# A change to a kernel

A Trainium2 kernel in raw Bass. Each change is traced through the code before it is run; then its result is given, and at the end why.

## The inputs

The reference program's inputs, by name, type and shape:

~~~text
x: float32 [32, 128, 512]
ctx_512: float32 [32, 128, 128]
g_xattn: float32 [1]
g_ffn: float32 [1]
L0_ffn_Wg1: float32 [8, 512]
L0_ffn_Wg2: float32 [8, 8]
L0_ffn_Wup: float32 [8, 256, 512]
L0_ffn_bup: float32 [8, 256]
L0_ffn_Wdown: float32 [8, 512, 256]
L0_ffn_bdown: float32 [8, 512]
~~~

## The kernel

This version passes the check below. Parts that the changes do not touch are left out, as marked.

~~~python
import concourse.bass as bass
from concourse import mybir
from contextlib import ExitStack
F32 = mybir.dt.float32
F32R = mybir.dt.float32r
BF16 = mybir.dt.bfloat16
I32 = mybir.dt.int32
U32 = mybir.dt.uint32
ALU = mybir.AluOpType
ACT = mybir.ActivationFunctionType
X_AXIS = mybir.AxisListType.X
P = 128
B, S, D = 32, 128, 512
KV, G, HD = 8, 4, 16
H = KV * G
E, HE = 8, 256
DC, HC = D // P, HE // P
PARTS = 6
QROWS = PARTS * HD
# ... lines 20 to 23 left out
REGION = P + B * S
TILES = 2 * B * S // P + E - 1
ROWS = E * REGION
WCHUNK = 512
WCOLS = E * (DC * HE + HC * D)
DOWN0 = E * DC * HE
EPS = 1e-5
# ... lines 31 to 38 stand in the diff
    return not isinstance(b, int) or 0 <= b < n
def turned(k, b):
# ... lines 41 to 43 left out
def wait(eng, sem, value):
    if not isinstance(value, int) or value > 0:
        eng.wait_ge(sem, value)
def pipeline(eng, step, steps, first, last, unroll):
    for s in range(first):
        step(s, s % unroll)
    with eng.Fori(0, (last - first) // unroll) as i:
        for u in range(unroll):
            step(i * unroll + (first + u), (first + u) % unroll)
    for s in range(last, steps):
        step(s, s % unroll)
def tile_pipeline(eng, step):
    first, unroll = 8, 16
    last = first + (TILES - first) // unroll * unroll
    for s in range(first):
        step(s, s % unroll, s == 0)
    with eng.Fori(0, (last - first) // unroll) as i:
        for u in range(unroll):
            step(i * unroll + (first + u), u, u == 0)
# ... lines 63 to 83 stand in the diff
        gates = sb("gates", [P, 2], F32)
        gates_raw = sb("gates_raw", [P, 2], F32)
        p12 = ExitStack()
# ... lines 87 to 93 stand in the diff
        c_in = [sb(f"c_in{i}", [P, P], F32, p1) for i in range(2)]
        q_nat = [sb(f"q_nat{i}", [P, H * 4 * HD], BF16, p1) for i in range(2)]
# ... lines 96 to 101 left out
        x_res = [sb(f"x_res{i}", [P, D], F32, p1) for i in range(2)]
        z_t = sb("z_t", [P, D], F32, p1)
# ... lines 104 to 107 left out
        before = sb("before", [P, P], BF16, p1)
# ... lines 109 to 116 left out
        mv_o = sb("mv_o", [P, 2], F32, p1)
        ve_o = sb("ve_o", [P, 1], F32, p1)
        rs_o = sb("rs_o", [P, 1], F32, p1)
        minus_half = sb("minus_half", [P, 1], F32, p1)
        eps = sb("eps", [P, 1], F32, p1)
        rden = sb("rden", [P, G * 4], F32, p1)
        th_sb = sb("th_sb", [E, S], F32, p1)
# ... lines 124 to 130 stand in the diff
        pos = sb("pos", [P, E], F32, p1)
# ... lines 132 to 145 stand in the diff
        t_sb = [sb(f"t_sb{i}", [P, HE], F32, p2) for i in range(2)]
# ... lines 147 to 153 stand in the diff
        row0 = sb("row0", [P, E], F32, p2)
        past = sb("past", [P, TILES * E], F32, p2)
        pastw = sb("pastw", [P, TILES * E], F32, p2)
        tile_e = sb("tile_e", [P, TILES], F32, p2)
        tile_r = sb("tile_r", [P, TILES], F32, p2)
        tab_e = sb("tab_e", [P, TILES], I32, p2)
        tab_r = sb("tab_r", [P, TILES], I32, p2)
        upto = sb("upto", [P, E * E], F32, p2)
        upton = sb("upton", [P, E * E], F32, p2)
# ... lines 163 to 180 stand in the diff
        const_dma = sem("const_dma")
        gate_ready = sem("gate_ready")
# ... lines 183 to 197 left out
        rden_done, att_done, res_done = (sem(n) for n in ("rden_done", "att_done", "res_done"))
        res_stored = [sem(f"res_stored{i}") for i in range(2)]
# ... lines 200 to 226 stand in the diff
        def ring2(b, p, per=16):
# ... lines 228 to 239 stand in the diff
                b, p = s - O_LOAD, (u - O_LOAD) % 2
                if valid(b):
                    wait(sp, q_lo, b - 1)
                    sp.dma_start(x_in[p][:, :], x_d[bass.ds(b, 1), :, :].rearrange("a s d -> (a s) d")).then_inc(x_loaded[p], 16)
# ... lines 244 to 250 left out
                if valid(b):
                    max_rows(b, p, 1)
                    wait(sp, z_done, b - 1)
                    wait(sp, res_stored[p], ring2(b - 2, p))
                    sp.dma_start(x_res[p][:, :], x_d[bass.ds(b, 1), :, :].rearrange("a s d -> (a s) d")).then_inc(res_loaded[p], 16)
                b, p = s - O_S, (u - O_S) % 2
                if valid(b):
# ... lines 258 to 269 stand in the diff
                sp.dma_start(dst[QROWS:QROWS + MROWS, MHALF * half:MHALF * (half + 1), :],
                             mt_sb[half][:, :]).then_inc(mrow[half], 16)
            pipeline(sp, step, STEPS, LOOP0, B, RING)
            for p in range(2):
                sp.wait_ge(res_stored[p], ring2(B - 2 + p, p))
            sp.drain().then_inc(phase1_over, 1)
            sp.wait_ge(phase1_over, 4)
            sp.wait_ge(scatter_over, 1)
# ... lines 278 to 319 stand in the diff
            def hold(i, n):
                wait(pool, held[i], n)
                g.tensor_tensor(tock[:, i:i + 1], tick[:, :], tick[:, :], ALU.mult).then_inc(held[i], 1)
            g.memset(ident_f[:, :], 0.0).then_inc(const_ready, 1)
            g.memset(ident_b[:, :], 0.0).then_inc(const_ready, 1)
            g.memset(before[:, :], 0.0).then_inc(const_ready, 1)
            g.memset(ones_b[:, :], 1.0).then_inc(const_ready, 1)
# ... lines 327 to 333 stand in the diff
                g.memset(nm_parts[i][:, :], 1.0).then_inc(const_ready, 1)
            g.iota(ebase[:, :], [[REGION, E]], base=P, channel_multiplier=0,
                   allow_small_or_imprecise_dtypes=True).then_inc(const_ready, 1)
            g.iota(run[:, :], [[REGION, E]], base=P, channel_multiplier=0,
                   allow_small_or_imprecise_dtypes=True).then_inc(const_ready, 1)
            g.iota(iota_t[:, :], [[1, TILES]], base=0, channel_multiplier=0,
# ... lines 340 to 346 stand in the diff
            g.affine_select(out=before[:, :], in_=before[:, :], compare_op=ALU.is_ge, fill=1.0, base=0,
                            pattern=[[-1, P]], channel_multiplier=1).then_inc(const_ready, 1)
            last = g.memset(v_aug[0][:, :].rearrange("p (k c) -> p k c", c=32)[:, :, HD:HD + 1], 1.0)
            for i in range(1, RING):
                last = g.memset(v_aug[i][:, :].rearrange("p (k c) -> p k c", c=32)[:, :, HD:HD + 1], 1.0)
            last.then_inc(const_ready, 1)
            def step(s, u):
                b0 = s - O_LOAD
                b1, p1_ = s - O_NORM, (u - O_NORM) % 2
                b5, p5_, q5 = s - O_OUT, (u - O_OUT) % 2, (u - O_OUT) % RING
                b8, q8 = s - O_SLOT, (u - O_SLOT) % RING
# ... lines 358 to 380 left out
                if valid(b1):
                    pool.wait_ge(k_mid, b1 + 1)
                    g.tensor_tensor(kn[:, :, 0, :], rem, kn[:, :, 1, :], ALU.subtract).then_inc(k_lo, 1)
                    pool.wait_ge(q_hi, b1 + 1)
                    g.tensor_tensor(xv, xv, qn[:, :, 1, :], ALU.subtract).then_inc(q_rem, 1)
# ... lines 386 to 392 stand in the diff
                if valid(b0):
                    pool.wait_ge(n_mv, b0 + 1)
                    wait(pool, n_done, b0)
                    g.tensor_tensor(ve_n[:, :], mv_n[:, 1:2], eps[:, :], ALU.add).then_inc(n_ve, 1)
                    pool.wait_ge(n_ve, b0 + 1)
                    g.tensor_tensor(rs_n[:, :], ve_n[:, :], minus_half[:, :], ALU.pow).then_inc(n_rs, 1)
                if valid(b5):
                    pool.wait_ge(o_mv, b5 + 1)
                    g.tensor_tensor(ve_o[:, :], mv_o[:, 1:2], eps[:, :], ALU.add).then_inc(o_ve, 1)
                    pool.wait_ge(o_ve, b5 + 1)
                    g.tensor_tensor(rs_o[:, :], ve_o[:, :], minus_half[:, :], ALU.pow).then_inc(o_rs, 1)
            pipeline(pool, step, STEPS, LOOP0, B, RING)
# ... lines 405 to 428 stand in the diff
            act.dma_start(gates_raw[:, 0:1], gx_d.rearrange("(a n) -> a n", a=1).to_broadcast([P, 1])).then_inc(const_dma, 16)
            act.dma_start(gates_raw[:, 1:2], gf_d.rearrange("(a n) -> a n", a=1).to_broadcast([P, 1])).then_inc(const_dma, 16)
# ... lines 431 to 437 stand in the diff
                b1, p1_, r1 = s - O_NORM, (u - O_NORM) % 2, (u - O_NORM) % RING
                b2, p2_ = s - O_QT, (u - O_QT) % 2
                b4 = s - O_ST
                b5 = s - O_OUT
                b6 = s - O_GATE
                for k in range(KV):
                    if valid(b4):
# ... lines 445 to 450 left out
                        a.activation(probs[:, k * G * S:(k + 1) * G * S], st_ps[k % 2][:, :], ACT.Exp,
                                     scale=HD ** -0.5).then_inc(exp_done, 1)
# ... lines 453 to 456 left out
                    if k not in TURN_DVE and valid(b2):
                        act.wait_ge(qt_done, b2 * KV + k + 1)
                        wait(act, st_done, (b2 - 2) * KV + k + 1)
                        a.activation(kq[p2_][0:QROWS, k * KQ:(k + 1) * KQ],
                                     qt_ps[k % 2][:, :].bitcast(BF16)[0:QROWS, 0:KQ], ACT.Copy).then_inc(qt_act, 1)
                    if k == 1 and valid(b5):
                        act.wait_ge(pv_done, 2 * b5 + 2)
# ... lines 464 to 471 stand in the diff
                    if k == 0 and valid(b1):
                        act.wait_ge(c_loaded[p1_], ring2(b1, p1_))
                        wait(act, qt_done, (b1 - 1) * KV)
                        kn = k_nat[p1_][:, :].rearrange("p (k j d) -> p k j d", j=PARTS, d=HD)
# ... lines 476 to 491 left out
                    if k == 6 and valid(b1):
                        wait(act, pv_done, 2 * (b1 - 3))
                        a.activation(v_aug[r1][:, :].rearrange("p (k c) -> p k c", c=32)[:, :, 0:HD],
                                     c_in[p1_][:, :].rearrange("p (k d) -> p k d", d=HD), ACT.Copy,
                                     scale=gates[:, 0:1]).then_inc(v_done, 1)
                    if k == 7 and valid(s):
# ... lines 498 to 529 stand in the diff
                          .rearrange("p (k c) -> p k c", c=G + 1)[:, :, 1:] for j in range(MROWS))
                cnt = 2 * b + half + 1
                if n == 0:
                    wait(dve, mt_done, cnt - 2)
# ... lines 534 to 542 left out
            def weights_sum(b, grp):
                o = bank_b[:, :].rearrange("p (g k c) -> p g k c", g=G, c=32)
                dve.wait_ge(on_done, 2 * b + grp + 1)
                v.reciprocal(rden[:, :].rearrange("p (g k) -> p g k", g=G), o[:, :, :, HD]).then_inc(rden_done, 1)
            def attend(b, q, grp):
# ... lines 548 to 556 stand in the diff
            def step(s, u):
                b0, p0_ = s - O_LOAD, (u - O_LOAD) % 2
                b1, p1_ = s - O_NORM, (u - O_NORM) % 2
                b2, p2_ = s - O_QT, (u - O_QT) % 2
                b3, p3_ = s - O_S, (u - O_S) % 2
# ... lines 562 to 568 stand in the diff
                        n = b3 * KV + k
                        dve.wait_ge(s_done, n + 1)
                        v.tensor_reduce(nmax[p3_][:, k * G:(k + 1) * G],
                                        s_ps[k % 2][:, :].rearrange("p (g t) -> p g t", g=G),
# ... lines 573 to 578 left out
                    if k == 0:
                        if valid(b7):
                            dve.wait_ge(lg_copied, b7 + 1)
                        if valid(b4):
# ... lines 583 to 589 stand in the diff
                        if valid(b8):
                            dve.wait_ge(pos_done, b8 + 1)
                            v.tensor_tensor_reduce(out=junk[:, 0:E], in0=m1[p8_][:, :], in1=pos[:, :], scale=1.0,
                                                   scalar=0.0, op0=ALU.mult, op1=ALU.add,
                                                   accum_out=slot_f[:, 0:1]).then_inc(slot_done, 1)
                            v.tensor_tensor_reduce(out=junk[:, E:2 * E], in0=m2[p8_][:, :], in1=pos[:, :], scale=1.0,
                                                   scalar=0.0, op0=ALU.mult, op1=ALU.add,
                                                   accum_out=slot_f[:, 1:2]).then_inc(slot_done, 1)
                    if k == 1:
                        if valid(b5):
                            weights_sum(b5, 0)
# ... lines 601 to 613 stand in the diff
                            dve.wait_ge(n_rs, b1 + 1)
                            v.tensor_scalar(x_in[p1_][:, :], x_in[p1_][:, :], mv_n[:, 0:1], rs_n[:, :], ALU.subtract,
# ... lines 616 to 631 stand in the diff
                    if k == 4:
# ... lines 633 to 679 left out
            def then(ins):
                step_of(ins)
                dve.wait_ge(tab_step, link[0])
# ... lines 683 to 696 left out
            pv_ = past[:, :].rearrange("p (t e) -> p t e", e=E)
            pw_ = pastw[:, :].rearrange("p (t e) -> p t e", e=E)
# ... lines 699 to 702 left out
            step_of(v.tensor_scalar(live[:, :], tile_e[:, :], float(E), None, ALU.is_lt))
            then(v.tensor_reduce(tile_r[:, :], pw_, X_AXIS, ALU.add))
            then(v.scalar_tensor_tensor(row_f[:, :], iota_t[:, :], float(P), tile_r[:, :], ALU.mult, ALU.add))
# ... lines 706 to 735 stand in the diff
                    wait(dve, up_done, t - 1)
                    v.tensor_tensor(zl[p][:, :], bank[p][:, :], zh[p][:, :].bitcast(F32),
                                    ALU.subtract).then_inc(zl_done, 1)
                t, p = s - 2, (u - 2) % 2
                if valid(t, TILES):
                    e = expert[0]
                    if isinstance(t, int) and t == 0:
                        dve.wait_ge(bup_loaded, 16)
                    dve.wait_ge(up_done, t + 1)
                    wait(dve, tanh_done, t - 1)
                    v.tensor_tensor(u_sb[p][:, :], bank[2 + p][:, 0:HE], bup[:, bass.ds(e * HE, HE)],
                                    ALU.add).then_inc(u_done, 1)
                    dve.wait_ge(tanh_done, t + 1)
# ... lines 749 to 780 stand in the diff
                b3, p3_ = s - O_S, (u - O_S) % 2
                b4, p4_, r4 = s - O_ST, (u - O_ST) % 2, (u - O_ST) % RING
                b5, r5 = s - O_OUT, (u - O_OUT) % RING
                b6, q6 = s - O_GATE, (u - O_GATE) % RING
                b7, p7_ = s - O_ROUTE, (u - O_ROUTE) % 2
                b8 = s - O_SLOT
                def weighted_sum(b, r, grp):
                    for j in range(4):
                        k = 4 * grp + j
                        last = t_.matmul(bank_a[32 * j:32 * j + 32, :], v_aug[r][:, 32 * k:32 * k + 32],
# ... lines 791 to 793 left out
                def rows_back(b, grp):
                    pe.wait_ge(o_copied, 2 * b + grp + 1)
                    for g_ in range(G):
                        last = t_.transpose(bank_b[:, P * g_:P * g_ + P], o_sb[:, S * g_:S * g_ + S], ident_f[:, :])
# ... lines 798 to 802 left out
                for k in range(KV):
                    if valid(b2):
# ... lines 805 to 811 left out
                        for g_ in range(G):
# ... lines 813 to 815 left out
                            last = t_.transpose(dst[4 * HD:QROWS, cols], q_nat[p2_][:, c0 + HD:c0 + 3 * HD],
                                                ident_b[:, :], tile_position=(0, 4 * HD))
                        last.then_inc(qt_done, 1)
                    if valid(b3):
# ... lines 820 to 823 left out
                        for g_ in range(G):
                            last = t_.matmul(s_ps[k % 2][:, P * g_:P * g_ + P],
# ... lines 826 to 870 left out
                    if k == 4 and valid(b6):
# ... lines 872 to 876 left out
                        for c in range(DC):
                            last = t_.matmul(bank_a[0:E, 0:S], wg1[:, c * E:(c + 1) * E], z_t[:, P * c:P * c + P],
# ... lines 879 to 918 left out
            pe.wait_ge(phase1_over, 4)
            pe.wait_ge(tab_done, 2)
            expert = [None, None]
            def tile_step(s, u, fresh):
# ... lines 923 to 931 stand in the diff
                t, p = s - 3, (u - 3) % 2
                if valid(t, TILES):
                    pe.wait_ge(h_done, t + 1)
                    for c in range(HC):
                        last = t_.transpose(bank[4 + p][:, P * c:P * c + P], h_sb[p][:, P * c:P * c + P], ident_f[:, :])
                    last.then_inc(ht_done, 1)
                t, p = s - 2, (u - 2) % 2
                if valid(t, TILES):
                    pe.wait_ge(zl_done, t + 1)
                    o = bank[2 + p][:, 0:HE]
                    for c in range(DC):
                        cols = bass.ds(expert[0] * (DC * HE) + c * HE, HE)
                        t_.matmul(o, zh[p][:, P * c:P * c + P], w_hi[:, cols], start=(c == 0), stop=False)
                        t_.matmul(o, zh[p][:, P * c:P * c + P], w_lo[:, cols], start=False, stop=False)
                        last = t_.matmul(o, zl[p][:, P * c:P * c + P], w_hi[:, cols], start=False, stop=(c == DC - 1))
                    last.then_inc(up_done, 1)
                t, p = s - 3, (u - 3) % 2
                if valid(t, TILES):
                    if fresh:
                        expert[1] = expert_of(pe, t)
                    wait(pe, y_done, t - 1)
                    pe.wait_ge(hl_done, t + 1)
                    for c in range(HC):
                        cols = bass.ds(expert[1] * (HC * D) + (DOWN0 + c * D), D)
                        o = bank[6 + p][:, :]
                        t_.matmul(o, hh[p][:, P * c:P * c + P], w_hi[:, cols], start=(c == 0), stop=False)
                        t_.matmul(o, hh[p][:, P * c:P * c + P], w_lo[:, cols], start=False, stop=False)
# ... lines 959 to 965 stand in the diff
    import concourse.bacc as bacc
# ... lines 967 to 981 left out
    for name in _INS:
# ... lines 983 to 989 stand in the diff
~~~

## The check

Each version is built for the chip and then run in the instruction-level simulator with its race detector on. The run must end, and the outputs must be finite and agree with the reference within bounds. A version can fail by a data race, a semaphore race, a deadlock, NaN or inf, wrong values, a read of memory that it has not written, or a refusal by the build. The simulator fills memory that was never written with NaN and refuses most reads of bytes that still belong to an earlier tile.

## Change 1, to the kernel above

~~~diff
--- before.py
+++ after.py
@@ -31,8 +31,9 @@
 O_LOAD, O_NORM, O_QT, O_S, O_ST, O_OUT, O_GATE, O_ROUTE, O_SLOT = range(9)
 STEPS = B + O_SLOT
 LOOP0 = 12
-MIXLAG = 4
-MIXRING = 8
+ZROW = D + 4
+TOK, GAP, IDX = D, D + 1, D + 2
+ZRING = 8
 TURN_DVE = (0, 2, 4)
 RING = 4
 def valid(b, n=B):
@@ -63,21 +64,19 @@
     for s in range(last, TILES + 4):
         step(s, s % unroll, s == last)
 def block_kernel(nc, x_d, ctx_d, gx_d, gf_d, wg1_d, wg2_d, w_d, bup_d, bdn_d, out_d):
-    slots_d = nc.dram_tensor("slots", (ROWS, D), F32, kind="Internal").ap()
-    y_d = nc.dram_tensor("expert_out", (TILES * P, D), F32, kind="Internal").ap()
-    x2_d = nc.dram_tensor("x2_scratch", (B, S, D), F32, kind="Internal").ap()
+    slots_d = nc.dram_tensor("slots", (ROWS, ZROW), F32, kind="Internal").ap()
     top = ExitStack()
     with top:
         def sb(name, shape, dt, stack=top):
             return stack.enter_context(nc.sbuf_tensor(name, shape, dt))
         def sem(name):
             return top.enter_context(nc.semaphore(name))
-        slot_all = sb("slot_all", [P, 2 * B], F32)
-        gap_all = sb("gap_all", [P, B], F32)
+        tok_all = sb("tok_all", [P, B], I32)
         run = sb("run", [P, E], F32)
         ebase = sb("ebase", [P, E], F32)
         tick = sb("tick", [P, 1], F32)
-        tock = sb("tock", [P, 3], F32)
+        tock = sb("tock", [P, 2], F32)
+        warm = sb("warm", [P, RING], F32)
         ident_f = sb("ident_f", [P, P], F32)
         iota_t = sb("iota_t", [P, TILES], F32)
         e_diff = sb("e_diff", [P, E * E], F32)
@@ -87,7 +86,7 @@
         w_hi = sb("w_hi", [P, WCOLS], F32R, p12)
         w_lo = sb("w_lo", [P, WCOLS], F32R, p12)
         p1 = ExitStack()
-        z = [sb(f"z{i}", [P, D], F32, p1) for i in range(RING)]
+        z = [sb(f"z{i}", [P, ZROW], F32, p1) for i in range(RING)]
         slot_i = [sb(f"slot_i{i}", [P, 2], I32, p1) for i in range(RING)]
         wst = sb("wst", [P, WCHUNK], F32, p1)
         x_in = [sb(f"x_in{i}", [P, D], F32, p1) for i in range(2)]
@@ -124,7 +123,6 @@
         lg_sb = [sb(f"lg_sb{i}", [P, E], F32, p1) for i in range(2)]
         top8 = sb("top8", [P, E], F32, p1)
         idx8 = sb("idx8", [P, E], U32, p1)
-        idxf = sb("idxf", [P, 2], F32, p1)
         m1 = [sb(f"m1_{i}", [P, E], F32, p1) for i in range(2)]
         m2 = [sb(f"m2_{i}", [P, E], F32, p1) for i in range(2)]
         m12 = [sb(f"m12_{i}", [P, E], BF16, p1) for i in range(2)]
@@ -132,14 +130,10 @@
         junk = sb("junk", [P, 3 * E], F32, p1)
         slot_f = sb("slot_f", [P, 2], F32, p1)
         p1.close()
-        p23 = ExitStack()
-        r_in = [sb(f"r_in{i}", [P, D], F32, p23) for i in range(MIXRING)]
-        coef = [sb(f"coef{i}", [P, B], F32, p23) for i in range(2)]
-        rows_all = sb("rows_all", [P, 2 * B], I32, p23)
         p2 = ExitStack()
         bup = sb("bup", [P, E * HE], F32, p2)
         bdn = sb("bdn", [P, E * D], F32, p2)
-        z_s = [sb(f"z_s{i}", [P, D], F32, p2) for i in range(RING)]
+        z_s = [sb(f"z_s{i}", [P, ZROW], F32, p2) for i in range(ZRING)]
         zh = [sb(f"zh{i}", [P, D], F32R, p2) for i in range(2)]
         zl = [sb(f"zl{i}", [P, D], F32R, p2) for i in range(2)]
         u_sb = [sb(f"u_sb{i}", [P, HE], F32, p2) for i in range(2)]
@@ -147,7 +141,13 @@
         h_sb = [sb(f"h_sb{i}", [P, HE], F32, p2) for i in range(2)]
         hh = [sb(f"hh{i}", [P, HE], F32R, p2) for i in range(2)]
         hl = [sb(f"hl{i}", [P, HE], F32R, p2) for i in range(2)]
-        y_sb = [sb(f"y_sb{i}", [P, D], F32, p2) for i in range(2)]
+        y_sb = [sb(f"y_sb{i}", [P, D], F32, p2) for i in range(RING)]
+        bias_y = [sb(f"bias_y{i}", [P, D], F32, p2) for i in range(2)]
+        egap = [sb(f"egap{i}", [P, 1], F32, p2) for i in range(RING)]
+        den = [sb(f"den{i}", [P, 1], F32, p2) for i in range(RING)]
+        rden_e = [sb(f"rden_e{i}", [P, 1], F32, p2) for i in range(RING)]
+        num = [sb(f"num{i}", [P, 1], F32, p2) for i in range(RING)]
+        coef = [sb(f"coef{i}", [P, 1], F32, p2) for i in range(RING)]
         count = sb("count", [P, E], F32, p2)
         ntile = sb("ntile", [P, E], F32, p2)
         tend = sb("tend", [P, E], F32, p2)
@@ -163,18 +163,9 @@
         live = sb("live", [P, TILES], F32, p2)
         row_f = sb("row_f", [P, TILES], F32, p2)
         drop = sb("drop", [P, E + 1], F32, p2)
-        shift = sb("shift", [P, 2 * B], F32, p2)
-        egap = sb("egap", [P, B], F32, p2)
-        sden = sb("sden", [P, B], F32, p2)
+        tab_s = sb("tab_s", [P, TILES], I32, p2)
         p2.close()
-        p23.close()
         p12.close()
-        p3 = ExitStack()
-        r_late = sb("r_late", [P, (B - MIXRING) * D], F32, p3)
-        g_idx = [sb(f"g_idx{i}", [P, 2], I32, p3) for i in range(MIXRING)]
-        y1 = [sb(f"y1_{i}", [P, D], F32, p3) for i in range(MIXRING)]
-        y2 = [sb(f"y2_{i}", [P, D], F32, p3) for i in range(MIXRING)]
-        p3.close()
         bank = [top.enter_context(nc.psum_tensor(f"bank{i}", [P, 512], F32)) for i in range(8)]
         s_ps, st_ps, qt_ps, bank_a, bank_b = bank[0:2], bank[2:4], bank[4:6], bank[6], bank[7]
         const_ready = sem("const_ready")
@@ -200,27 +191,23 @@
         o_stats, o_mv, o_ve, o_rs, z_done = (sem(n) for n in ("o_stats", "o_mv", "o_ve", "o_rs", "z_done"))
         zt_done, zt_copied, lg1_done, th_done, lg2_done, lg_copied = (
             sem(n) for n in ("zt_done", "zt_copied", "lg1_done", "th_done", "lg2_done", "lg_copied"))
-        top_done, idx_done, idxf_done, masks_done, m12_done, gap_done = (
-            sem(n) for n in ("top_done", "idx_done", "idxf_done", "masks_done", "m12_done", "gap_done"))
-        rank_done, pos_done, run_done, slot_done, sloti_done, slotall_done = (
-            sem(n) for n in ("rank_done", "pos_done", "run_done", "slot_done", "sloti_done", "slotall_done"))
+        top_done, idx_done, idxf_done, masks_done, m12_done, tok_done = (
+            sem(n) for n in ("top_done", "idx_done", "idxf_done", "masks_done", "m12_done", "tok_done"))
+        rank_done, pos_done, run_done, slot_done, sloti_done = (
+            sem(n) for n in ("rank_done", "pos_done", "run_done", "slot_done", "sloti_done"))
         scattered = [sem(f"scattered{i}") for i in range(RING)]
-        phase1_over, phase2_over = sem("phase1_over"), sem("phase2_over")
+        phase1_over = sem("phase1_over")
         bup_loaded, bdn_loaded, scatter_over = sem("bup_loaded"), sem("bdn_loaded"), sem("scatter_over")
-        tab_step, tab_done, pads_done, exp2_done, coef_step = (
-            sem(n) for n in ("tab_step", "tab_done", "pads_done", "exp2_done", "coef_step"))
-        tile_loaded = [sem(f"tile_loaded{i}") for i in range(RING)]
+        tab_step, tab_done, pads_done, start_done = (
+            sem(n) for n in ("tab_step", "tab_done", "pads_done", "start_done"))
+        tile_loaded = [sem(f"tile_loaded{i}") for i in range(ZRING)]
+        egap_done, den_done, num_done, coef_done, bias_done = (
+            sem(n) for n in ("egap_done", "den_done", "num_done", "coef_done", "bias_done"))
         ft_done, zh_done, zl_done, up_done, u_done, tanh_done, h_done = (
             sem(n) for n in ("ft_done", "zh_done", "zl_done", "up_done", "u_done", "tanh_done", "h_done"))
         ht_done, hh_done, hl_done, dn_done, y_done = (sem(n) for n in ("ht_done", "hh_done", "hl_done", "dn_done", "y_done"))
-        y_stored = [sem(f"y_stored{i}") for i in range(2)]
-        held = [sem(f"held{i}") for i in range(3)]
-        gi_done = sem("gi_done")
-        y1_loaded = [sem(f"y1_loaded{i}") for i in range(MIXRING)]
-        y2_loaded = [sem(f"y2_loaded{i}") for i in range(MIXRING)]
-        r_loaded = [sem(f"r_loaded{i}") for i in range(MIXRING)]
-        mix1, mix2 = sem("mix1"), sem("mix2")
-        stored = [sem(f"stored{i}") for i in range(MIXRING)]
+        landed = [sem(f"landed{i}") for i in range(RING)]
+        held = [sem(f"held{i}") for i in range(2)]
         def expert_of(eng, t):
             return eng.value_load(tab_e[0:1, bass.ds(t, 1)], min_val=0, max_val=E - 1)
         block = top.enter_context(nc.Block())
@@ -228,12 +215,8 @@
             return (b - p) * (per // 2) + per
         def ring4(b, q, per):
             return (b - q) * (per // 4) + per
-        def mixed(b, q):
-            return (b - q) * (16 // MIXRING) + 16
-        def residual(b):
-            if isinstance(b, int) and b < MIXRING:
-                return r_in[b][:, :]
-            return r_late[:, bass.ds(b * D - MIXRING * D, D)]
+        def added(t, q):
+            return (t - q) * (16 // RING) + 32
         @block.sync
         def _(sp):
             def step(s, u):
@@ -258,12 +241,12 @@
                     max_rows(b, p, 0)
                 b, p = s - O_OUT, (u - O_OUT) % 2
                 if isinstance(s, int) and s == 2:
-                    sp.wait_ge(const_ready, 22)
+                    sp.wait_ge(const_ready, 24)
                     sp.dma_start(slots_d.rearrange("(e r) d -> r e d", e=E)[0:P, :, :],
-                                 z_t[:, :].unsqueeze(1).to_broadcast([P, E, D])).then_inc(pads_done, 16)
+                                 z[0][:, :].unsqueeze(1).to_broadcast([P, E, ZROW])).then_inc(pads_done, 16)
                 if valid(b):
                     sp.wait_ge(res_done, b + 1)
-                    sp.dma_start(x2_d[bass.ds(b, 1), :, :].rearrange("a s d -> (a s) d"), x_res[p][:, :]).then_inc(res_stored[p], 16)
+                    sp.dma_start(out_d[bass.ds(b * S, S), :], x_res[p][:, :]).then_inc(res_stored[p], 16)
             def max_rows(b, p, half):
                 sp.wait_ge(mt_copied, 2 * b + half + 1)
                 dst = kq[p][:, :].rearrange("r (m s) -> r m s", s=S)
@@ -278,42 +261,19 @@
             sp.wait_ge(pads_done, 16)
             sp.wait_ge(tab_done, 1)
             def tile_step(s, u, fresh):
-                t, r = s, u % RING
+                t, r = s, u % ZRING
                 if valid(t, TILES):
                     row = sp.value_load(tab_r[0:1, bass.ds(t, 1)], min_val=0, max_val=ROWS - P)
-                    wait(sp, ft_done, t - RING + 1)
+                    if not isinstance(t, int) or t >= ZRING:
+                        sp.wait_ge(landed[r % RING], added(t - ZRING, r % RING))
                     sp.dma_start(z_s[r][:, :], slots_d[bass.ds(row, P), :]).then_inc(tile_loaded[r], 16)
                     if isinstance(t, int) and t == 1:
                         sp.dma_start(bup[:, :], bup_d.to_broadcast([P, E * HE])).then_inc(bup_loaded, 16)
                     if isinstance(t, int) and t == 3:
                         sp.dma_start(bdn[:, :], bdn_d.to_broadcast([P, E * D])).then_inc(bdn_loaded, 16)
-                q = s - (TILES + 4 - MIXRING)
-                if isinstance(s, int) and q >= 0:
-                    load_residual(q, q)
-                t, p = s - 4, u % 2
-                if valid(t, TILES):
-                    sp.wait_ge(y_done, t + 1)
-                    sp.dma_start(y_d[bass.ds(t * P, P), :], y_sb[p][:, :]).then_inc(y_stored[p], 16)
-            def load_residual(b, q):
-                sp.dma_start(residual(b), x2_d[bass.ds(b, 1), :, :].rearrange("a s d -> (a s) d")).then_inc(r_loaded[q], 16)
             tile_pipeline(sp, tile_step)
-            for p in range(2):
-                last = TILES - 1 - (TILES - 1 - p) % 2
-                sp.wait_ge(y_stored[p], ring2(last, p))
-            sp.drain().then_inc(phase2_over, 1)
-            sp.wait_ge(phase2_over, 5)
-            def mix_step(s, q):
-                b = s + MIXRING
-                if valid(b):
-                    sp.wait_ge(r_loaded[q], mixed(s, q))
-                    load_residual(b, q)
-                b, q = s - MIXLAG, (q - MIXLAG) % MIXRING
-                if valid(b):
-                    sp.wait_ge(mix2, b + 1)
-                    sp.dma_start(out_d[bass.ds(b, 1), :, :].rearrange("a s d -> (a s) d"), residual(b)).then_inc(stored[q], 16)
-            pipeline(sp, mix_step, B + MIXLAG, 2 * MIXRING, B - MIXRING, MIXRING)
-            for q in range(MIXRING):
-                sp.wait_ge(stored[q], mixed(B - MIXRING + q, q))
+            for q in range(RING):
+                sp.wait_ge(landed[q], added(TILES - 1 - (TILES - 1 - q) % RING, q))
         @block.gpsimd
         def _(pool):
             g = nc.gpsimd
@@ -327,7 +287,7 @@
             g.memset(minus_half[:, :], -0.5).then_inc(const_ready, 1)
             g.memset(eps[:, :], EPS).then_inc(const_ready, 1)
             g.memset(tick[:, :], 1.0).then_inc(const_ready, 1)
-            g.memset(z_t[:, :], 0.0).then_inc(const_ready, 1)
+            g.memset(z[0][:, :], 0.0).then_inc(const_ready, 1)
             for i in range(RING):
                 g.memset(v_aug[i][:, :], 0.0).then_inc(const_ready, 1)
             for i in range(2):
@@ -340,7 +300,9 @@
                    allow_small_or_imprecise_dtypes=True).then_inc(const_ready, 1)
             g.iota(e_diff[:, :], [[-1, E], [1, E]], base=0, channel_multiplier=0,
                    allow_small_or_imprecise_dtypes=True).then_inc(const_ready, 1)
-            pool.wait_ge(const_ready, 18)
+            g.iota(tok_all[:, :], [[S, B]], base=0, channel_multiplier=1).then_inc(const_ready, 1)
+            pool.wait_ge(const_ready, 19)
+            g.iota(z[0][:, TOK:TOK + 1].bitcast(I32), [[0, 1]], base=B * S, channel_multiplier=1).then_inc(const_ready, 1)
             for m in (ident_f, ident_b):
                 g.affine_select(out=m[:, :], in_=m[:, :], compare_op=ALU.not_equal, fill=1.0, base=0,
                                 pattern=[[-1, P]], channel_multiplier=1).then_inc(const_ready, 1)
@@ -386,7 +348,7 @@
                 if valid(b5):
                     pool.wait_ge(res_loaded[p5_], ring2(b5, p5_))
                     pool.wait_ge(att_done, 2 * b5 + 2)
-                    g.tensor_tensor(x_res[p5_][:, :], x_res[p5_][:, :], z[q5][:, :], ALU.add).then_inc(res_done, 1)
+                    g.tensor_tensor(x_res[p5_][:, :], x_res[p5_][:, :], z[q5][:, 0:D], ALU.add).then_inc(res_done, 1)
                 if valid(b1):
                     pool.wait_ge(q_mid, b1 + 1)
                     g.tensor_tensor(qn[:, :, 3, :], xv, qn[:, :, 2, :], ALU.subtract).then_inc(q_lo, 1)
@@ -405,24 +367,22 @@
             for q in range(RING):
                 pool.wait_ge(scattered[q], ring4(B - RING + q, q, 32))
             pool.drain().then_inc(scatter_over, 1)
-            pool.drain().then_inc(phase2_over, 1)
-            pool.wait_ge(phase2_over, 5)
-            def mix_step(s, q):
-                b = s
-                if isinstance(b, int) and b < MIXRING:
-                    idx = rows_all[:, 2 * b:2 * b + 2]
-                else:
-                    pool.wait_ge(mix2, b - MIXRING + 1)
-                    hold(1, b - MIXRING)
-                    g.tensor_copy(g_idx[q][:, :], rows_all[:, bass.ds(b * 2, 2)]).then_inc(gi_done, 1)
-                    pool.wait_ge(gi_done, b - MIXRING + 1)
-                    hold(2, b - MIXRING)
-                    idx = g_idx[q][:, :]
-                for j, (y, done) in enumerate(((y1[q], y1_loaded[q]), (y2[q], y2_loaded[q]))):
-                    g.indirect_dma_start(out=y[:, :], out_offset=None, in_=y_d,
-                                         in_offset=bass.IndirectOffsetOnAxis(ap=idx[:, j:j + 1], axis=0)
-                                         ).then_inc(done, 16)
-            pipeline(pool, mix_step, B, 2 * MIXRING, B, MIXRING)
+            for q in range(RING):
+                pool.dma_start(warm[0:E, q:q + 1], wg2_d[:, q:q + 1]).then_inc(landed[q], 16)
+            pool.wait_ge(start_done, 1)
+            def tile_step(s, u, fresh):
+                t, q, r = s - 4, (u - 4) % RING, (u - 4) % ZRING
+                if valid(t, TILES):
+                    begun_at = pool.value_load(tab_s[0:1, bass.ds(t, 1)], min_val=0, max_val=TILES)
+                    for d in range(1, RING):
+                        k = (q - d) % RING
+                        pool.wait_ge(landed[k], ((begun_at + (RING - 1 - k)) >> 2) * 16 + 16)
+                    pool.wait_ge(y_done, t + 1)
+                    hold(1, t)
+                    g.indirect_dma_start(
+                        out=out_d, out_offset=bass.IndirectOffsetOnAxis(ap=z_s[r][:, TOK:TOK + 1].bitcast(I32), axis=0),
+                        in_=y_sb[q][:, :], in_offset=None, compute_op=ALU.add).then_inc(landed[q], 16)
+            tile_pipeline(pool, tile_step)
         @block.scalar
         def _(act):
             a = nc.scalar
@@ -431,7 +391,7 @@
             act.dma_start(wg1[:, :], wg1_d).then_inc(const_dma, 16)
             act.dma_start(wg2[:, :], wg2_d).then_inc(const_dma, 16)
             act.wait_ge(const_dma, 64)
-            act.wait_ge(const_ready, 22)
+            act.wait_ge(const_ready, 24)
             a.activation(gates[:, :], gates_raw[:, :], ACT.Tanh).then_inc(gate_ready, 1)
             act.wait_ge(gate_ready, 1)
             def step(s, u):
@@ -464,8 +424,6 @@
                         act.wait_ge(on_done, 2 * b5 + 1)
                         a.activation(o_sb[:, :], bank_a[:, :], ACT.Copy).then_inc(o_copied, 1)
                     if k == 2 and valid(b6):
-                        if isinstance(b6, int) and b6 == 0:
-                            act.wait_ge(pads_done, 16)
                         act.wait_ge(zt_done, b6 + 1)
                         wait(act, lg1_done, b6)
                         a.activation(z_t[:, :], bank_b[:, :], ACT.Copy).then_inc(zt_copied, 1)
@@ -498,32 +456,46 @@
                         act.wait_ge(w_loaded, 16 * (s + 1))
                         a.activation(w_hi[:, bass.ds(s * WCHUNK, WCHUNK)], wst[:, :], ACT.Copy).then_inc(w_hi_done, 1)
             pipeline(act, step, STEPS, LOOP0, B, RING)
-            act.wait_ge(gap_done, B)
             act.drain().then_inc(phase1_over, 1)
             act.wait_ge(phase1_over, 4)
-            a.activation(egap[:, :], gap_all[:, :], ACT.Exp).then_inc(exp2_done, 1)
+            act.wait_ge(tab_done, 2)
             def tile_step(s, u, fresh):
+                if valid(s - 3, TILES):
+                    expert = expert_of(act, s - 3)
                 t, p = s - 3, (u - 3) % 2
                 if valid(t, TILES):
                     act.wait_ge(ht_done, t + 1)
                     wait(act, dn_done, t - 1)
-                    a.activation(hh[p][:, :], bank[4 + p][:, 0:HE], ACT.Copy).then_inc(hh_done, 1)
-                t, p = s - 1, (u - 1) % 2
+                    a.activation(hh[p][:, :], bank[4 + p][:, 0:HE], ACT.Copy, scale=0.5).then_inc(hh_done, 1)
+                t, p, q, r = s - 1, (u - 1) % 2, (u - 1) % RING, (u - 1) % ZRING
                 if valid(t, TILES):
                     act.wait_ge(ft_done, t + 1)
                     wait(act, up_done, t - 1)
                     a.activation(zh[p][:, :], bank[p][:, :], ACT.Copy).then_inc(zh_done, 1)
+                    wait(act, coef_done, t - RING + 1)
+                    a.activation(egap[q][:, :], z_s[r][:, GAP:GAP + 1], ACT.Exp).then_inc(egap_done, 1)
+                t, p, q = s - 3, (u - 3) % 2, (u - 3) % RING
+                if valid(t, TILES):
+                    if isinstance(t, int) and t == 0:
+                        act.wait_ge(bdn_loaded, 16)
+                    act.wait_ge(coef_done, t + 1)
+                    wait(act, y_done, t - 1)
+                    a.activation(bias_y[p][:, :], bdn[:, bass.ds(expert * D, D)], ACT.Copy,
+                                 scale=coef[q][:, :]).then_inc(bias_done, 1)
+                t, q = s - 1, (u - 1) % RING
+                if valid(t, TILES):
+                    act.wait_ge(egap_done, t + 1)
+                    a.activation(den[q][:, :], egap[q][:, :], ACT.Copy, bias=1.0).then_inc(den_done, 1)
                 t, p = s - 2, (u - 2) % 2
                 if valid(t, TILES):
                     act.wait_ge(u_done, t + 1)
                     wait(act, h_done, t - 1)
                     a.activation(t_sb[p][:, :], u_sb[p][:, :], ACT.Tanh, scale=0.5).then_inc(tanh_done, 1)
             tile_pipeline(act, tile_step)
-            act.drain().then_inc(phase2_over, 1)
         @block.vector
         def _(dve):
             v = nc.vector
-            dve.wait_ge(const_ready, 22)
+            dve.wait_ge(const_ready, 24)
             def max_part(b, p, half, n):
                 src = nmax[p][:, H // 2 * half:H // 2 * (half + 1)].rearrange("p (k g) -> p k g", g=G)
                 hi, lo = (nm_parts[half][:, MHALF * j:MHALF * (j + 1)]
@@ -548,9 +520,11 @@
                 o = bank_b[:, :].rearrange("p (g k c) -> p g k c", g=G, c=32)
                 dve.wait_ge(rden_done, 2 * b + grp + 1)
                 if grp == 0:
+                    if isinstance(b, int) and b == 0:
+                        dve.wait_ge(pads_done, 16)
                     wait(dve, scattered[q], ring4(b - RING, q, 32))
                 v.tensor_tensor(
-                    z[q][:, :].rearrange("p (k g d) -> p g k d", g=G, d=HD)[:, :, 4 * grp:4 * grp + 4, :],
+                    z[q][:, 0:D].rearrange("p (k g d) -> p g k d", g=G, d=HD)[:, :, 4 * grp:4 * grp + 4, :],
                     o[:, :, :, 0:HD],
                     rden[:, :].rearrange("p (g k) -> p g k", g=G).unsqueeze(3).to_broadcast([P, G, 4, HD]),
                     ALU.mult).then_inc(att_done, 1)
@@ -562,7 +536,7 @@
                 b4 = s - O_ST
                 b5, p5_, q5 = s - O_OUT, (u - O_OUT) % 2, (u - O_OUT) % RING
                 b6, p6_, q6 = s - O_GATE, (u - O_GATE) % 2, (u - O_GATE) % RING
-                b7, p7_ = s - O_ROUTE, (u - O_ROUTE) % 2
+                b7, p7_, q7 = s - O_ROUTE, (u - O_ROUTE) % 2, (u - O_ROUTE) % RING
                 b8, p8_, q8 = s - O_SLOT, (u - O_SLOT) % 2, (u - O_SLOT) % RING
                 for k in range(KV):
                     if valid(b3):
@@ -583,7 +557,7 @@
                             max_copy(b4, 1, bank_a)
                         if valid(b6):
                             dve.wait_ge(o_rs, b6 + 1)
-                            v.tensor_scalar(z[q6][:, :], x_res[p6_][:, :], mv_o[:, 0:1], rs_o[:, :], ALU.subtract,
+                            v.tensor_scalar(z[q6][:, 0:D], x_res[p6_][:, :], mv_o[:, 0:1], rs_o[:, :], ALU.subtract,
                                             ALU.mult).then_inc(z_done, 1)
                         if valid(b7):
                             v.max(top8[:, :], lg_sb[p7_][:, :]).then_inc(top_done, 1)
@@ -601,13 +575,13 @@
                         if valid(b8):
                             dve.wait_ge(slot_done, 2 * b8 + 2)
                             v.tensor_copy(slot_i[q8][:, :], slot_f[:, :]).then_inc(sloti_done, 1)
-                            v.tensor_copy(slot_all[:, bass.ds(b8 * 2, 2)], slot_f[:, :]).then_inc(slotall_done, 1)
                         if valid(b5):
                             attend(b5, q5, 0)
                         if valid(b7):
                             dve.wait_ge(top_done, b7 + 1)
-                            v.tensor_tensor(gap_all[:, bass.ds(b7, 1)], top8[:, 1:2], top8[:, 0:1],
-                                            ALU.subtract).then_inc(gap_done, 1)
+                            v.tensor_tensor(z[q7][:, GAP:GAP + 1], top8[:, 1:2], top8[:, 0:1],
+                                            ALU.subtract).then_inc(tok_done, 1)
+                            v.tensor_copy(z[q7][:, TOK:TOK + 1].bitcast(I32), tok_all[:, bass.ds(b7, 1)]).then_inc(tok_done, 1)
                             v.max_index(idx8[:, :], top8[:, :], lg_sb[p7_][:, :]).then_inc(idx_done, 1)
                     if k == 2:
                         if valid(b1):
@@ -616,16 +590,16 @@
                                             ALU.mult).then_inc(n_done, 1)
                         if valid(b7):
                             dve.wait_ge(idx_done, b7 + 1)
-                            v.tensor_copy(idxf[:, :], idx8[:, 0:2]).then_inc(idxf_done, 1)
+                            v.tensor_copy(z[q7][:, IDX:IDX + 2], idx8[:, 0:2]).then_inc(idxf_done, 1)
                     if k == 3:
                         if valid(b7):
                             dve.wait_ge(idxf_done, b7 + 1)
-                            v.tensor_scalar(m1[p7_][:, :], e_diff[:, 0:E], idxf[:, 0:1], None,
+                            v.tensor_scalar(m1[p7_][:, :], e_diff[:, 0:E], z[q7][:, IDX:IDX + 1], None,
                                             ALU.is_equal).then_inc(masks_done, 1)
                         if valid(b3):
                             max_part(b3, p3_, 0, 0)
                         if valid(b7):
-                            v.tensor_scalar(m2[p7_][:, :], e_diff[:, 0:E], idxf[:, 1:2], None,
+                            v.tensor_scalar(m2[p7_][:, :], e_diff[:, 0:E], z[q7][:, IDX + 1:IDX + 2], None,
                                             ALU.is_equal).then_inc(masks_done, 1)
                         if valid(b3):
                             max_part(b3, p3_, 0, 1)
@@ -706,30 +680,19 @@
             v.scalar_tensor_tensor(tab_r[:, :], row_f[:, :], row0[:, 0:1], live[:, :], ALU.add,
                                    ALU.mult).then_inc(tab_done, 1)
             v.tensor_scalar(tab_e[:, :], tile_e[:, :], float(E - 1), None, ALU.min).then_inc(tab_done, 1)
-            bv = pastw[:, 0:2 * B * E].rearrange("p (n e) -> p n e", e=E)
-            then(v.tensor_tensor(bv, slot_all[:, :].unsqueeze(2).to_broadcast([P, 2 * B, E]),
-                                 ebase[:, :].unsqueeze(1).to_broadcast([P, 2 * B, E]), ALU.is_ge))
-            then(v.tensor_tensor(bv, bv, drop[:, 0:E].unsqueeze(1).to_broadcast([P, 2 * B, E]), ALU.mult))
-            then(v.tensor_reduce(shift[:, :], bv, X_AXIS, ALU.add))
-            then(v.tensor_tensor(rows_all[:, :], slot_all[:, :], shift[:, :], ALU.subtract))
-            dve.wait_ge(exp2_done, 1)
-            then(v.tensor_scalar(sden[:, :], egap[:, :], 1.0, None, ALU.add))
-            then(v.reciprocal(sden[:, :], sden[:, :]))
-            dve.wait_ge(gate_ready, 1)
-            then(v.tensor_scalar(coef[0][:, :], sden[:, :], gates[:, 1:2], None, ALU.mult))
-            v.tensor_tensor(coef[1][:, :], coef[0][:, :], egap[:, :], ALU.mult).then_inc(coef_step, 1)
+            then(v.tensor_tensor(pw_, pv_, tend[:, :].unsqueeze(1).to_broadcast([P, TILES, E]), ALU.mult))
+            v.tensor_reduce(tab_s[:, :], pw_, X_AXIS, ALU.max).then_inc(start_done, 1)
             dve.wait_ge(tab_done, 2)
-            expert = [None, None]
+            expert = [None]
             def tile_step(s, u, fresh):
-                expert[1] = expert[0]
                 if valid(s - 2, TILES):
                     expert[0] = expert_of(dve, s - 2)
                 t, p = s - 3, (u - 3) % 2
                 if valid(t, TILES):
                     dve.wait_ge(hh_done, t + 1)
                     wait(dve, dn_done, t - 1)
-                    v.tensor_tensor(hl[p][:, :], bank[4 + p][:, 0:HE], hh[p][:, :].bitcast(F32),
-                                    ALU.subtract).then_inc(hl_done, 1)
+                    v.scalar_tensor_tensor(hl[p][:, :], bank[4 + p][:, 0:HE], 0.5, hh[p][:, :].bitcast(F32),
+                                           ALU.mult, ALU.subtract).then_inc(hl_done, 1)
                 t, p = s - 1, (u - 1) % 2
                 if valid(t, TILES):
                     dve.wait_ge(zh_done, t + 1)
@@ -749,32 +712,29 @@
                     wait(dve, ht_done, t - 1)
                     v.scalar_tensor_tensor(h_sb[p][:, :], t_sb[p][:, :], 1.0, u_sb[p][:, :], ALU.add,
                                            ALU.mult).then_inc(h_done, 1)
-                t, p = s - 3, (u - 3) % 2
-                if valid(t, TILES):
-                    e = expert_of(dve, t) if fresh else expert[1]
-                    if isinstance(t, int) and t == 0:
-                        dve.wait_ge(bdn_loaded, 16)
+                t, q, r = s - 2, (u - 2) % RING, (u - 2) % ZRING
+                if valid(t, TILES):
+                    dve.wait_ge(den_done, t + 1)
+                    v.tensor_scalar(num[q][:, :], z_s[r][:, IDX:IDX + 1], tile_e[:, bass.ds(t, 1)], egap[q][:, :],
+                                    ALU.is_equal, ALU.max).then_inc(num_done, 1)
+                    wait(dve, bias_done, t - RING + 1)
+                    v.reciprocal(rden_e[q][:, :], den[q][:, :]).then_inc(num_done, 1)
+                    dve.wait_ge(num_done, 2 * t + 2)
+                    v.tensor_scalar(coef[q][:, :], num[q][:, :], rden_e[q][:, :], gates[:, 1:2], ALU.mult,
+                                    ALU.mult).then_inc(coef_done, 1)
+                t, p, q = s - 3, (u - 3) % 2, (u - 3) % RING
+                if valid(t, TILES):
+                    dve.wait_ge(bias_done, t + 1)
                     dve.wait_ge(dn_done, t + 1)
-                    wait(dve, y_stored[p], ring2(t - 2, p))
-                    v.scalar_tensor_tensor(y_sb[p][:, :], bank[6 + p][:, :], 0.5, bdn[:, bass.ds(e * D, D)],
+                    if not isinstance(t, int) or t >= RING:
+                        dve.wait_ge(landed[q], added(t - RING, q))
+                    v.scalar_tensor_tensor(y_sb[q][:, :], bank[6 + p][:, :], coef[q][:, :], bias_y[p][:, :],
                                            ALU.mult, ALU.add).then_inc(y_done, 1)
             tile_pipeline(dve, tile_step)
-            dve.drain().then_inc(phase2_over, 1)
-            def mix_step(s, q):
-                b = s
-                dve.wait_ge(r_loaded[q], mixed(b, q))
-                dve.wait_ge(y1_loaded[q], mixed(b, q))
-                v.scalar_tensor_tensor(residual(b), y1[q][:, :], coef[0][:, bass.ds(b, 1)], residual(b),
-                                       ALU.mult, ALU.add).then_inc(mix1, 1)
-                dve.wait_ge(mix1, b + 1)
-                dve.wait_ge(y2_loaded[q], mixed(b, q))
-                v.scalar_tensor_tensor(residual(b), y2[q][:, :], coef[1][:, bass.ds(b, 1)], residual(b),
-                                       ALU.mult, ALU.add).then_inc(mix2, 1)
-            pipeline(dve, mix_step, B, MIXRING, B, MIXRING)
         @block.tensor
         def _(pe):
             t_ = nc.tensor
-            pe.wait_ge(const_ready, 22)
+            pe.wait_ge(const_ready, 24)
             pe.wait_ge(const_dma, 64)
             def step(s, u):
                 b2, p2_ = s - O_QT, (u - O_QT) % 2
@@ -923,9 +883,9 @@
                 expert[1] = expert[0]
                 if valid(s - 2, TILES):
                     expert[0] = expert_of(pe, s - 2)
-                t, p, r = s - 1, (u - 1) % 2, (u - 1) % RING
-                if valid(t, TILES):
-                    pe.wait_ge(tile_loaded[r], ring4(t, r, 16))
+                t, p, r = s - 1, (u - 1) % 2, (u - 1) % ZRING
+                if valid(t, TILES):
+                    pe.wait_ge(tile_loaded[r], (t - r) * (16 // ZRING) + 16)
                     for c in range(DC):
                         last = t_.transpose(bank[p][:, P * c:P * c + P], z_s[r][:, P * c:P * c + P], ident_f[:, :])
                     last.then_inc(ft_done, 1)
@@ -959,7 +919,6 @@
                         last = t_.matmul(o, hl[p][:, P * c:P * c + P], w_hi[:, cols], start=False, stop=(c == HC - 1))
                     last.then_inc(dn_done, 1)
             tile_pipeline(pe, tile_step)
-            pe.drain().then_inc(phase2_over, 1)
 _INS = ["x", "ctx_512", "g_xattn", "g_ffn", "wg1", "wg2", "w", "bup", "bdn"]
 def kernel(x, ctx_512, g_xattn, g_ffn, L0_ffn_Wg1, L0_ffn_Wg2, L0_ffn_Wup, L0_ffn_bup, L0_ffn_Wdown, L0_ffn_bdown):
     import numpy as np
@@ -983,7 +942,7 @@
         a = np.ascontiguousarray(data[name])
         arrays[f"in_{name}"] = a
         args.append(nc.dram_tensor(f"in_{name}", a.shape, mybir.dt.from_np(a.dtype), kind="ExternalInput").ap())
-    out = nc.dram_tensor("out", (B, S, D), F32, kind="ExternalOutput").ap()
+    out = nc.dram_tensor("out", (B * S + P, D), F32, kind="ExternalOutput").ap()
     block_kernel(nc, *args, out)
     r = run_bass_kernel_spmd(nc, [arrays], core_ids=[0])
-    return r.results[0]["out"]
+    return r.results[0]["out"][0:B * S].reshape(B, S, D)
~~~

### Trace

**Step 1. Inventory in diff order.**
- Constants: `MIXLAG`, `MIXRING` go; `ZROW = D + 4`, `TOK, GAP, IDX`, `ZRING = 8` come.
- DRAM: `slots_d` rows widen to 516; `y_d`, `x2_d` go.
- SBUF: `slot_all`, `gap_all`, `idxf`, `r_in`, `rows_all`, `r_late`, `g_idx`, `y1`, `y2` go; `tok_all`, `warm`, wider `z`, eight `z_s`, four `y_sb`, `bias_y`, `egap`, `den`, `rden_e`, `num`, `coef`, `tab_s` come.
- Semaphores: `phase2_over`, `y_stored`, `stored`, mix and residual sets go; `landed[4]`, `start_done`, `egap_done`, `den_done`, `num_done`, `coef_done`, `bias_done` come; `gap_done` becomes `tok_done`; `held` shrinks to two.
- SP: pads come from `z[0]`, residual goes to `out_d`, the `z_s` reload waits on `landed`.
- Pool: two iotas, warm DMAs, a scatter-add into `out_d`.
- ACT: halved `hh`, `egap`, `bias_y`, `den`.
- DVE: extra `z` columns, `tab_s`, routing coefficient, new `y_sb`.
- PE: ring of eight. Output: `B * S + P` rows, sliced on return.

**Step 2. Constant counts.** Is 24 reached? The old total was 22. The `z_t` memset becomes the `z[0]` memset, and one increment each comes from `tok_all` and the `TOK` iota, giving 24. The iota follows `pool.wait_ge(const_ready, 19)`: the old 18 plus `tok_all`, so the memset is complete before the iota overwrites its column.

**Step 3. Pads against z[0].** The pad DMA reads `z[0]` at SP step 2. Its first later writer is `attend` for b = 0, and there `dve.wait_ge(pads_done, 16)` stands before the write. The later `GAP`, `TOK`, `IDX` writes follow on that queue. The old ACT wait protected `z_t`, which no longer feeds the pads.

**Step 4. Extra columns.** `top8` gives `GAP`, `tok_all` gives `TOK`, `idx8` gives both `IDX` columns, all at `O_ROUTE`, one step before `slot_i`. The slot scatter's own lines are left out; its index comes from the later `sloti_done`. Columns 512 to 515 thus have writers, and pads hold 0 in three and `B*S + p` in `TOK`.

**Step 5. Space in phase 2.** Per partition, removal of `r_in` (16384), old `coef` (256), `rows_all` (256), `shift` (256), `egap` and `sden` (256) frees 17408 bytes. Additions are `z_s` 16512 - 8192 = 8320, `y_sb` 4096, `bias_y` 4096, `tab_s` 284 and twenty `[P,1]` tensors, 80 before padding. About 16.9 KB replaces 17.4 KB. Phase 1 gains 64 and loses 8, while the permanent set loses more than 200.

**Step 6. Arithmetic.** For a second choice, `is_equal` gives 0 and `max` gives `egap`; for a first choice it gives 1. `rden_e` is 1/(1+egap), and the gate multiplies it. `hh` and `hl` now carry the 0.5 through `scale=0.5` and the 0.5 multiply, so bank 6/7 already holds the halved product. `bias_y` is coef times the bias. The sum is the old result, weighted.

**Step 7. Engine cycle?** At step s, DVE computes coef for tile s-2 after `den_done`, which ACT issued at s-1. ACT's bias for s-3 uses a coef finished at DVE step s-1. ACT's `coef_done` wait before `egap` of tile s-1 asks for s-4 tiles, that is, tiles through s-5. DVE's y for s-3 waits on bias at ACT step s, before ACT's tanh for s-2, which needs `u_done` and, through `h_done`, h for tiles through s-4. No circle closes.

**Step 8. Rings.** `added(0,0)` is 32: 16 from the warm DMA and 16 from tile 0. `added(4,0)` is 48. For `tile_loaded`, t = 8, r = 0 gives 8*2+16 = 32, its second load. In the loop s = 8 + 16i + u, so s and u agree modulo 8 and modulo 4. SP reloads `z_s` for t only after tile t-8 landed, which closes the reuse of the index column. DVE rewrites `y_sb[q]` only after tile t-4 landed, so scatter-adds in one slot do not overlap.

**Step 9. Warm increment.** At t = 0 Pool waits on `landed[1..3]`, not `landed[0]`. At t = 1, with a start of 0, the wait on `landed[0]` is for 16. Were warm 0 and scatter 0 both in flight on `landed[0]`, either DMA's partial increments could help meet it. Nothing depends on that early value, because the same expert's tiles share no real token. It remains a weaker semaphore suspicion.

**Step 10. Which adds are ordered?** `tab_s` is the maximum of `past * tend`, the start tile of t's expert. For slot k, `(begun_at + 3 - k) >> 2` counts earlier tiles in that slot. With start 5: slot 0 gives 2 (tiles 0, 4), slot 1 gives 1, slot 2 gives 1, slot 3 gives 1. Earlier experts' adds therefore land first, the own slot being covered through `y_done` and step 8. Tiles inside one expert that are fewer than four apart stay unordered, safe only if their rows differ.

**Step 11. Tiles beyond the live ones.** With B = 32, TILES = 71; 8192 assignments fill L = sum of ceil(n_e/128) tiles, between 64 and 71. `tab_r` multiplies by `live`, so each dead tile loads row 0 on: expert 0's 128 pad rows, with `TOK = B*S + p`. Every dead tile thus adds into all 128 spare rows of `out_d`. For all of them `past` is set at every expert, so `tab_s` equals L.

Take L = 68: tiles 68, 69, 70 are dead. Tile 69 waits for tiles below 68 and for `y_done` of 69. DVE's y for 69 waits on `landed` of tile 65; SP's load for it waited on tile 61. Nothing waits for 68. Tiles 68 and 69 read and write the same spare rows unordered. The Trainium skill's DMA page says nothing holds the bytes between an accumulate's read and write, and that DMAs on one queue are not ordered. Two dead tiles suffice.

**Step 12. Spare rows' first contents.** The residual stores cover only rows 0 to 4095. The spare rows are accumulated into without a store. Pad values themselves are finite (egap 1, den 2). Whether the output tensor begins zeroed is not shown; NaN there would stay in rows cut off on return.

**Step 13. Weighing.** Returned rows trace to correct values. Two scatter-adds by dead tiles meet in the spare rows with no wait between them whenever L is 69 or less, which is likely. The uninitialised spare rows and the warm increment rank below, being dependent on unseen treatment. The forecast is a data race on `out_d`, with a pass still possible if the detector does not resolve indirect rows.

Verdict before the run: it fails with a data race (chance of passing: 40 in 100).

### Result

The version was refused by the build.

~~~text
ValueError: Your last dimension for in_wg2 ap.ap=[[8, 8]] isn't contiguous! This results in O(n) DMAs for 1 element each. Fix or silence with `dma_start(..., allow_slow_non_contiguous=True)` or `with nc.allow_non_contiguous_dma(reason=...)`, which add [1, 1] padding
  line 946, in kernel: block_kernel(nc, *args, out)
  line 277, in block_kernel: @block.gpsimd
  line 371, in _: pool.dma_start(warm[0:E, q:q + 1], wg2_d[:, q:q + 1]).then_inc(landed[q], 16)
~~~

## Trying a fix

The build refuses `pool.dma_start(warm[0:E, q:q + 1], wg2_d[:, q:q + 1])`, a line that change 1 adds. `wg2_d` is 8 by 8, so one column is eight elements, each eight apart. That is the `[[8, 8]]` of the message, whose last dimension has step 8 and so would need a DMA per element. The trace counted the 16 that this DMA brings to `landed[q]` but never looked at its source. A repair that leaves `added` and Pool's waits as they are has to keep that 16 for every slot and either silence the refusal as the message says or read contiguous runs. Whole rows of `wg2_d` do so, as in the ACT load of `wg2`; `warm` then needs E columns per slot to keep the four destinations apart. The warm DMA must also have ended before scatter 0 adds to `landed[0]`, the doubt of step 9, so Pool can wait for each 16 to be sure of it.

~~~diff
--- before.py
+++ after.py
@@ -77,5 +77,5 @@
         tick = sb("tick", [P, 1], F32)
         tock = sb("tock", [P, 2], F32)
-        warm = sb("warm", [P, RING], F32)
+        warm = sb("warm", [P, RING * E], F32)
         ident_f = sb("ident_f", [P, P], F32)
         iota_t = sb("iota_t", [P, TILES], F32)
@@ -369,5 +369,7 @@
             pool.drain().then_inc(scatter_over, 1)
             for q in range(RING):
-                pool.dma_start(warm[0:E, q:q + 1], wg2_d[:, q:q + 1]).then_inc(landed[q], 16)
+                pool.dma_start(warm[0:E, q * E:(q + 1) * E], wg2_d[:, :]).then_inc(landed[q], 16)
+            for q in range(RING):
+                pool.wait_ge(landed[q], 16)
             pool.wait_ge(start_done, 1)
             def tile_step(s, u, fresh):
~~~

Each warm source is now the whole 8 by 8 table, contiguous, into its own eight columns, and every slot still gets 16, so `added` holds. `warm` grows by 112 bytes per partition, less than the permanent set lost. The new waits order scatter 0 after warm 0. The refusal hid everything that runs: the unordered adds of dead tiles into the spare rows, step 11, remain the main danger, along with the spare rows' first contents. Chance of passing: 50 in 100.

The patched version failed with a data race.

~~~text
RaceCondition: Single-core race (core 0)
READ(out) without proper synchronization with prior op WRITE(out) that updates landed3 to 288, but this READ only waited on landed3 >= 272. Both are SDMA packets (numbered per (queue, engine) ring, over the whole run, in the order their producers registered them): prior is packet #135 on SWDGE queue 0 (qPoolDynamic) engine 0; current is packet #136 on SWDGE queue 0 (qPoolDynamic) engine 0: same ring (engine 0), but no packet from #135 up to (not including) #136 carries DMB, and a bit on the later packet itself orders nothing before it. Remedy: DMB on the earlier packet (or one between them) if [cut]
[cut]
~~~

### A second try, on top of the first

The build fault is gone, and a second one that it hid now shows. `landed3` reaches 288 = 16 + 17 * 16 with tile 67, the 17th tile of slot 3. The reader waited only for 272, which `((begun_at + 0) >> 2) * 16 + 16` gives for a start of 64 to 67; packet #136 follows #135, so it is likely tile 68. Step 11 holds: dead tiles all load the pads of row 0, so all add to rows `B * S + p`, yet change 1 gives each of them L, the count of live tiles, as `tab_s`. None waits for an earlier dead tile. A dead tile has to start at its own number. Writing that into the last expert's column of `pw_` suffices: it is 0 for live tiles and L, never above t, for dead ones. The message is cut after its remedy begins.

~~~diff
--- before.py
+++ after.py
@@ -684,4 +684,5 @@
             v.tensor_scalar(tab_e[:, :], tile_e[:, :], float(E - 1), None, ALU.min).then_inc(tab_done, 1)
             then(v.tensor_tensor(pw_, pv_, tend[:, :].unsqueeze(1).to_broadcast([P, TILES, E]), ALU.mult))
+            then(v.scalar_tensor_tensor(pw_[:, :, E - 1], tile_e[:, :], float(E), iota_t[:, :], ALU.is_ge, ALU.mult))
             v.tensor_reduce(tab_s[:, :], pw_, X_AXIS, ALU.max).then_inc(start_done, 1)
             dve.wait_ge(tab_done, 2)
~~~

A live tile keeps the start of its expert. A dead tile t now waits in the other three slots for every tile below t, and `y_done` covers its own slot, so adds into the spare rows come one after another. Only earlier tiles are awaited, so no circle forms. `then` orders the new write, with no new tensor. Left are the spare rows' first contents and any fault in the values, neither shown by the run. Chance of passing: 80 in 100.

The patched version passed the check.

The run confirms that the build takes whole-table loads and that a start of t for dead tiles cures the race; the patched version was not run on a chip. The Pool waits for 16 had no run alone, so they are not proven. The last cause's "None waits for an earlier dead tile" is too wide: with L = 64, tile 68 waits for tile 64 through `added`. The lines that fill `past`, `tend` and `tile_e` are left out, so what the last column of `pw_` holds for live and dead tiles is inferred from how those tables are used. Dead tiles give up overlapping adds; spare rows still have no first store.

## Why change 1 failed

Two rules decide the case. In raw Bass, as here, the builder refuses a `dma_start` whose last dimension is not contiguous, unless that is explicitly allowed. The Trainium skill's page on DMA gives the ground: such a dimension lowers to one descriptor per element. Before the change, `wg2_d` was loaded only as a whole.

The second rule concerns the accumulating DMA. It reads its destination and writes it later; within one ring a later packet's read is not ordered after an earlier packet's write, and across engines nothing is ordered. Two adds into the same rows therefore need a wait that shows the first one complete, or an explicit drain on Pool, between them. Before the change no DMA accumulated into `out_d`: each tile was stored to its own rows of `y_d`, dead tiles included, and there were no spare rows to share.

The trace in hindsight. No step tested the operands of the warm transfer. Step 1 listed "warm DMAs", and steps 8 and 9 counted their increment as 16 on `landed[q]`, assuming the call would build. The printed slice `wg2_d[:, q:q + 1]` already shows one column of a row-major matrix. With a printed call to flag, the legality question should have come before the semaphore counts.

Step 11's race between dead tiles was hidden by the refusal and then borne out by the second run. In the patched version a dead tile's start is its own number, so that gap is gone. The doubt of step 9 is met by Pool's waits for 16 before the first scatter-add. Step 12's spare rows still get no first store, and the check passed with them so. Step 13 forecast a data race: the wrong kind of failure for the version as it stood, and the right one once it could be built.

To carry over. When a change adds a DMA, even one that only primes a semaphore, work out the source's last dimension after slicing: a single column of a row-major DRAM matrix is strided, and in raw Bass, as here, this builder refuses it unless it is explicitly allowed. A refusal also leaves every later suspicion open: accumulating DMAs that share rows, even rows that are thrown away, need a wait or an explicit drain on Pool between them.
